# A change to a kernel

A Trainium2 kernel in Tile. Each change is traced through the code before it is run; then its result is given, and at the end why.

## The inputs

From the reference program:

~~~python
kernel_name = 'mk_flamingo_gated_d1_seqx_r4_b3d528'
~~~

The reference program's inputs, by name, type and shape:

~~~text
x: float32 [4, 512, 256]
ctx_1024: float32 [4, 512, 256]
g_xattn: float32 [1]
g_ffn: float32 [1]
L0_xattn_W_kv: float32 [256, 512]
L0_xattn_W_q: float32 [256, 256]
L0_xattn_W_proj: float32 [256, 256]
L0_xattn_b_proj: float32 [256]
L0_ffn_gate_w: float32 [8, 256]
L0_ffn_w_up: float32 [8, 768, 256]
L0_ffn_w_down: float32 [8, 256, 384]
L0_ffn_sg_gate: float32 [384, 256]
L0_ffn_sg_up: float32 [384, 256]
L0_ffn_sg_down: float32 [256, 384]
~~~

## The kernel

This version passes the check below. Parts that the changes do not touch are left out, as marked.

~~~python
from contextlib import ExitStack
from itertools import islice
import concourse.bass as bass
import concourse.tile as tile
from concourse import mybir
from concourse.masks import make_identity
from concourse._compat import with_exitstack
F32 = mybir.dt.float32
FR = mybir.dt.float32r
BF = mybir.dt.bfloat16
I32 = mybir.dt.int32
U32 = mybir.dt.uint32
AF = mybir.ActivationFunctionType
ALU = mybir.AluOpType
AX = mybir.AxisListType
ENG = mybir.EngineType
PSUM = bass.MemoryType.PSUM
DRAM = bass.MemoryType.DRAM
P = 128
B, S, D = 4, 512, 256
H, HD = 16, 16
NT = S // P
GH = 4
NG = H // GH
E, F = 8, 384
N = B * S
RG = N + P
ROWS = E * RG + P
NSLOT = (2 * N) // P + E - 1
# ... lines 30 to 45 stand in the diff
    ctx: ExitStack,
    tc: tile.TileContext,
    x: bass.AP,
    memT: bass.AP,
    g_x: bass.AP,
    g_f: bass.AP,
    wkv: bass.AP,
    wq: bass.AP,
    wp: bass.AP,
    bp: bass.AP,
    gateT: bass.AP,
    upT: bass.AP,
    dnT: bass.AP,
    sguT: bass.AP,
    sdT: bass.AP,
    out: bass.AP,
):
    nc = tc.nc
    class Light:
        def __init__(self, n=0):
            self.n = n
    class InOrder:
        def __init__(self, eng):
            self.eng = eng
        def __getattr__(self, name):
            f = getattr(self.eng, name)
# ... lines 72 to 77 left out
    acts, vecs, gps = InOrder(nc.scalar), InOrder(nc.vector), InOrder(nc.gpsimd)
    const = ctx.enter_context(tc.tile_pool(name="const", bufs=1))
    dram = ctx.enter_context(tc.tile_pool(name="dram", bufs=1, space=DRAM))
    psum = ctx.enter_context(tc.tile_pool(name="psum", bufs=2, space=PSUM))
    def bank(tag, name):
        return psum.tile([P, 512], F32, tag=tag, name=name, bufs=NB[tag])
    def split(hi, lo, src, spare=None):
        if spare is not None:
            scalar.copy(spare, src)
        scalar.copy(hi, src)
        if spare is not None:
            nc.gpsimd.tensor_tensor(lo, spare, hi.bitcast(F32), ALU.subtract)
        else:
            vector.tensor_tensor(lo, src, hi.bitcast(F32), ALU.subtract)
    def part(hi, lo, src, eng, act=None):
        (act or scalar).copy(hi, src)
        eng.tensor_tensor(lo, src, hi.bitcast(F32), ALU.subtract)
    def mm3(ps, lh, ll, rh, rl, n, pause=0):
# ... lines 96 to 102 left out
    def run(*gens):
        for g in gens:
            for _ in g:
                pass
    def chain(*gens):
        for g in gens:
            yield from g
    def idle(n):
        for _ in range(n):
            yield
    shx = ctx.enter_context(ExitStack())
    shp = shx.enter_context(tc.tile_pool(name="shp", bufs=1, side="right"))
    late = ExitStack()
    lp1 = late.enter_context(tc.tile_pool(name="lp1", bufs=1, side="right"))
    att = ExitStack()
    aw = att.enter_context(tc.tile_pool(name="aw", bufs=1))
    ap2 = att.enter_context(tc.tile_pool(name="ap2", bufs=2))
# ... lines 120 to 123 left out
    WU = 2 * 2 * F
    WD = 3 * D
    sh = shp.tile([P, WU + WD], FR, name="sh")
    sl = shp.tile([P, WU + WD], FR, name="sl")
    wh = aw.tile([P, 2, 3 * D], FR, name="wh")
    wl = aw.tile([P, 2, 3 * D], FR, name="wl")
    ph = lp1.tile([P, 2, D], FR, name="ph")
    pl = lp1.tile([P, 2, D], FR, name="pl")
    gh = lp1.tile([P, 2, E], FR, name="gh")
    gl = lp1.tile([P, 2, E], FR, name="gl")
    tg = const.tile([P, 2], F32, name="tg")
    tgx = tg[:, 0:1]
    tgf = tg[:, 1:2]
    tgb = lp1.tile([P, D], F32, name="tgb")
# ... lines 138 to 145 stand in the diff
    wait = mybir.DependencyInfo(mybir.DependencyClass.Sync, mybir.DependencyReason.DATA)
    def load_x(b):
        xt = lp1.tile([P, NT, D], F32, tag="xt", name=f"xt_{b}", bufs=3)
        for i in range(2):
            InOrder(nc.sync).dma_start(
                out=xt[:, 2 * i : 2 * i + 2, :], in_=x[b, i * HT : (i + 1) * HT].rearrange("(t p) d -> p t d", p=P)
            )
        xin[b] = xt
    def load_c(b):
        ch = aw.tile([P, 2, S], FR, tag="ch", name=f"ch_{b}")
        cl = aw.tile([P, 2, S], FR, tag="cl", name=f"cl_{b}")
        ct = aw.tile([P, 2, S], F32, tag="ct", name=f"ct_{b}")
        InOrder(nc.sync).dma_start(out=ct, in_=memT[b].rearrange("(c p) n -> p c n", p=P))
        cin[b] = ch, cl, ct
    def load_w(src, nm, eng=None):
        w = src.shape[1]
# ... lines 162 to 168 stand in the diff
            vecs.bn_stats(st[:, t, :], xs(t))
            if t:
                vecs.bn_aggr(mv[:, t - 1, :], st[:, t - 1, :])
            yield Light()
        vecs.bn_aggr(mv[:, NT - 1, :], st[:, NT - 1, :])
# ... lines 174 to 179 stand in the diff
        early[nm] = h, y
    def layernorm(xs, outs, nm, vec, pool):
        st = lp1.tile([P, NT, 6], F32, tag="ln_st", name=f"lnst_{nm}", bufs=2)
        mv = lp1.tile([P, NT, 2], F32, tag="ln_mv", name=f"lnmv_{nm}", bufs=LNB)
        for t in range(NT):
            vec.bn_stats(st[:, t, :], xs(t))
            vec.bn_aggr(mv[:, t, :], st[:, t, :])
        y = lp1.tile([P, NT], F32, tag="ln_y", name=f"lny_{nm}", bufs=LNB)
        pool.tensor_scalar(y, mv[:, :, 1], 1e-5, None, ALU.add)
        pool.tensor_tensor(y, y, mhalf.to_broadcast([P, NT]), ALU.pow)
        yield
        for t in range(NT):
            vec.tensor_scalar(outs(t), xs(t), mv[:, t, 0:1], y[:, t : t + 1], ALU.subtract, ALU.mult)
    def spare(nm, on):
        return ap2.tile([P, S], F32, tag="spare", name=f"spare_{nm}", bufs=3) if on else None
    def halves_of(hi, lo, src, nm, relief):
        if relief == 2:
            sp = spare(nm, True)
            acts.copy(sp, src)
            nc.gpsimd.tensor_copy(hi, sp)
            nc.gpsimd.tensor_tensor(lo, sp, hi.bitcast(F32), ALU.subtract)
            yield
        elif relief:
            sp = spare(nm, True)
            acts.copy(sp, src)
            acts.copy(hi, src)
            nc.gpsimd.tensor_tensor(lo, sp, hi.bitcast(F32), ALU.subtract)
            yield
        else:
# ... lines 209 to 224 stand in the diff
    for i in range(3):
        qst.append(aw.tile([P, 2, 2, S], FR, name=f"qst{i}"))
        kst.append(aw.tile([P, 2, S], FR, name=f"kst{i}"))
    def fill_stacks(i, eng):
        eng.memset(qst[i].bitcast(F32), 0.0)
        eng.memset(kst[i].bitcast(F32), 1.0)
    def fill_vext(i):
        gps.memset(vext[i][:, :, :, HD:32], 0.0)
        gps.memset(vext[i][:, :, :, HD : HD + 1], 1.0)
    def prep_c(b):
        ch, cl, ct = cin[b]
        for c in range(2):
            part(ch[:, c], cl[:, c], ct[:, c], nc.gpsimd, acts)
            yield Light()
# ... lines 239 to 247 stand in the diff
            yield Light(D_XN if t == NT - 1 else 0)
# ... lines 249 to 254 stand in the diff
        tl = aw.tile([P, 2, S], FR, tag="tl", name=f"tl_{b}")
        xtt[b] = th, tl
        yield from transposed(lambda t, c: xn[:, t, c * P : (c + 1) * P], th, tl, f"x{b}")
        yield D_LO
    def values(b):
        ch, cl, _ = cin[b]
        for t in range(NT):
            ps = bank("ms", f"v_{b}_{t}")
            yield from mm3(
# ... lines 264 to 271 left out
            acts.copy(vext[b % 2][:, t, :, 0:HD], ps[:, 0:D].rearrange("p (h d) -> p h d", d=HD))
            yield
    def heads(n, sides=(1, 0), pinned=None, queue=None):
        b, j = n // 2, n % 2
        for side in sides:
            hi, lo = cin[b][:2] if side else xtt[b]
            ps = bank("ms" if n else "st", f"p_{n}_{side}")
            c0 = side * D + j * P
            yield from mm3(
# ... lines 281 to 283 left out
                lambda c: hi[:, c, :],
                lambda c: lo[:, c, :],
# ... lines 286 to 288 left out
            hl = ap2.tile([P, 2, S], FR, tag="hl", name=f"hl_{n}_{side}")
            if pinned:
                part(hl[:, 0, :], hl[:, 1, :], ps, *pinned)
            else:
                yield from halves_of(hl[:, 0, :], hl[:, 1, :], ps, f"h{n}_{side}", RH[side] if n > 1 else 0)
            dd = dram.tile([8, 48, S], F32, name=f"dd_{n}_{side}")
# ... lines 295 to 297 left out
            written.add((n, side))
            yield
    def stack(gg, sides=(1, 0), queue=None):
# ... lines 301 to 303 left out
        for side in sides:
            src = dds[n, side][o : o + GH].rearrange("(i t) r n -> t r i n", t=2)
            for t in range(2):
                r = slice(64 * t, 64 * t + 48)
                (queue or nc.sync).dma_start(out=k[r] if side else q[r, :, t, :], in_=src[t])
    def maxima(groups):
        def finish(gg, mx):
            mps = bank("ms", f"mt_{gg}")
            tensor.transpose(mps[0 : GH * NT, 0:P], mx.rearrange("p h t -> p (h t)"), ident)
            mt = ap2.tile([GH * NT, P], FR, tag="mt", name=f"mtn_{gg}")
            acts.activation(mt, mps[0 : GH * NT, 0:P], AF.Copy, scale=-1.0)
            nc.sync.dma_start(out=qst[gg % 3].bitcast(F32)[P - 1 : P], in_=mt.bitcast(F32))
# ... lines 316 to 335 left out
        for _ in range(D_MT):
            yield
        finish(*prev)
    def exact(gg):
# ... lines 340 to 342 left out
            attns[b] = (lp1 if b % 2 else aw).tile([P, NT, D], F32, tag="attn", name=f"attn_{b}")
# ... lines 344 to 354 left out
        for kt in range(NT):
            et = ap2.tile([P, GH, S], F32, tag="et", name=f"et_{gg}_{kt}")
            for i in range(GH):
                u = NT * kt + i
                if gg > 0 and u == D_AVS:
                    state["avs"]()
                if gg > 0 and u == D_FIN:
                    state["fin"]()
                more = gg == B * NG - 1 or (gg == B * NG - 2 and kt >= 2)
                ps = bank("mx" if more and i % 2 else "st", f"st_{gg}_{kt}_{i}")
# ... lines 365 to 367 left out
                acts.activation(et[:, i, :], ps, AF.Exp, scale=0.25)
                if i == 1:
# ... lines 370 to 373 left out
                    elif gg > 0:
                        state["av"]()
# ... lines 376 to 379 left out
        def copy_av():
            av_s = ap2.tile([P, S], F32, tag="avs", name=f"avs_{gg}", bufs=1)
            acts.copy(av_s, av)
            state["av_s"] = av_s
        def fin():
            attn = attns[b]
            av_s = state["av_s"]
# ... lines 387 to 391 left out
            vecs.reciprocal(rc, pv[:, :, HD])
            vecs.tensor_tensor(
                attn[:, :, g * 64 : (g + 1) * 64].rearrange("p t (h d) -> p t h d", d=HD),
                pv[:, :, 0:HD].rearrange("p (t h) d -> p t h d", t=NT),
                rc.rearrange("p (t h) -> p t h", t=NT).unsqueeze(3).to_broadcast([P, NT, GH, HD]),
                ALU.mult,
            )
        state["av"] = last_av
# ... lines 400 to 413 stand in the diff
                ps[:, 0:D],
                lambda c: ah[:, c, t * P : (t + 1) * P],
                lambda c: al[:, c, t * P : (t + 1) * P],
# ... lines 417 to 441 stand in the diff
            lambda c: gh[:, c, :],
            lambda c: gl[:, c, :],
# ... lines 444 to 477 stand in the diff
                ALU.is_equal,
            )
        mb = lp1.tile([P, NT, E], BF, tag="mb", name=f"mb_{b}")
        small.tensor_tensor(mb, oh[:, :, 0, :], oh[:, :, 1, :], ALU.add)
        for t in range(NT):
            i = b * NT + t
            small.tensor_tensor(macc[:, i + 1, :], macc[:, i, :], mb[:, t, :], ALU.add)
        small.tensor_scalar(sm[:, 2, :], sm[:, 1, :], 1.0, None, ALU.add)
        yield Light(D_RK)
        rp = bank("ms", f"rk_{b}")
        tensor.matmul(rp[:, 0 : NT * E], tri, mb.rearrange("p t e -> p (t e)"), start=True, stop=False)
        tensor.matmul(
            rp[:, 0 : NT * E],
            ones_bf,
            macc[:, b * NT : (b + 1) * NT, :].rearrange("p t e -> p (t e)"),
            start=False,
# ... lines 494 to 516 stand in the diff
                    out=rows_d,
                    out_offset=bass.IndirectOffsetOnAxis(ap=di[:, t, c : c + 1].bitcast(U32), axis=0),
                    in_=ent[:, t, c, :],
                    in_offset=None,
                    bounds_check=ROWS - 1,
                    oob_is_err=True,
                )
                tc.add_manual_dep(i.ins, state["pad"].ins.name, wait, reason="rows are filled once the pads lie there")
                tc.declare_no_dep(i.ins, group="rows", reason="no two scatters write the same row")
                tc.add_to_no_dep_group("rows", i.ins)
                scatters.append(i)
    def slot_table():
# ... lines 529 to 556 stand in the diff
    vecs.memset(ones_bf, 1.0)
    ones_w = lp1.tile([P, S], BF, tag="ls", name="ones_w")
    vecs.memset(ones_w, 1.0)
    ps = bank("ms", "warm")
    for _ in range(WARM):
        tensor.matmul(ps[:, 0:P], ones_bf, ones_bf, start=True, stop=True)
    load_x(0)
# ... lines 564 to 570 left out
    sync.dma_start(out=tg[:, 0:1], in_=g_x.rearrange("(o c) -> o c", o=1).to_broadcast([P, 1]))
    sync.dma_start(out=tg[:, 1:2], in_=g_f.rearrange("(o c) -> o c", o=1).to_broadcast([P, 1]))
    sync.dma_start(out=tgb, in_=bp.rearrange("(o c) -> o c", o=1).to_broadcast([P, D]))
    fill_stacks(0, gps)
    xt = xin[0]
    xn = aw.tile([P, NT, D], F32, tag="xn", name="xn_0")
    ln = layernorm(lambda t: xt[:, t, :], lambda t: xn[:, t, :], "a0", vecs, gps)
    next(ln)
    part(wh[:, :, wk], wl[:, :, wk], stk, vecs, acts)
    run(ln)
    ch, cl, ct = cin[0]
    for c in range(2):
        part(ch[:, c], cl[:, c], ct[:, c], gps, acts)
    part(wh[:, :, wq_], wl[:, :, wq_], stq, vecs, acts)
    th = aw.tile([P, 2, S], FR, tag="th", name="th_0")
    tl = aw.tile([P, 2, S], FR, tag="tl", name="tl_0")
    xtt[0] = th, tl
    for c in range(2):
        ps = bank("ms", f"tp_x0_{c}")
        for t in range(NT):
            tensor.transpose(ps[:, t * P : (t + 1) * P], xn[:, t, c * P : (c + 1) * P], ident)
        part(th[:, c], tl[:, c], ps, vecs, acts)
    run(heads(0, (1,), (vecs, acts), sync), heads(0, (0,), (vecs, acts), sync))
    stack(0, (1, 0), sync)
    ps = bank("ms", "warm")
    for _ in range(WARM2):
        tensor.matmul(ps, ones_bf, ones_w, start=True, stop=True)
    fill_stacks(1, gps)
    acts.activation(tg, tg, AF.Tanh)
    part(wh[:, :, wv], wl[:, :, wv], stv, vecs, acts)
    vecs.tensor_scalar(tgb, tgb, tgx, None, ALU.mult)
    run(moments(lambda t: xin[1][:, t, :], "a1"))
# ... lines 603 to 607 left out
    run(moments(lambda t: xin[2][:, t, :], "a2"))
# ... lines 609 to 616 left out
    slots = lp1.tile([1, NSLOT, E], F32, name="slots")
    gps.iota(
        slots, pattern=[[1, NSLOT], [0, E]], base=0, channel_multiplier=0, allow_small_or_imprecise_dtypes=True
# ... lines 620 to 622 left out
    def rest_of_start():
        stp, stg = load_w(wp, "p"), load_w(gateT, "g")
# ... lines 625 to 642 left out
    def shared_weights():
        pieces = [(sguT, c * P, k * F, F) for c in range(2) for k in range(2)]
# ... lines 645 to 647 left out
        for src, r, c, w in pieces + [(None, 0, 0, 0)]:
            if src is not None:
                st = ap2.tile([P, F], F32, tag="sst", name=f"sst_{o}")
# ... lines 651 to 658 left out
    class Turns:
        def __init__(self):
            self.now, self.open, self.chains, self.credit = 0, None, [], 0
        def add(self, *gens, first=False):
            c = [chain(*gens), self.now, first]
            self.chains.insert(0 if first else len(self.chains), c)
            return c
        def turn(self, rest=False):
            self.now += 1
            self.credit = min(self.credit + RATE, CAP)
            due = [c for c in self.chains if c[1] <= self.now and (c[2] or not rest)]
            if self.open:
                due = [self.open]
            while due and self.credit > 0:
                self.credit -= self.take(due.pop(0))
                if self.open:
                    break
        def take(self, c):
            r = next(c[0], "end")
            light = isinstance(r, Light)
            if light:
                r = r.n
            self.open = c if r is True else None
            if isinstance(r, str):
                self.chains.remove(c)
            else:
                c[1] = self.now + 1 + (0 if r is True else r or 0)
            return COST if light else 1
        def finish(self, c):
            while c in self.chains:
                self.take(self.open or c)
    turns = Turns()
    first = turns.add(values(0), heads(1))
    m = maxima(range(B * NG))
    for k in range(LEAD):
        next(m)
        turns.turn()
    turns.finish(first)
    load_c(1)
    stack(2)
    posts = [post(b) for b in range(B)]
    pending = []
    def until(u):
        while turns.now < u:
            yield Light(u - turns.now - 1)
    later = [g for b in range(B - 1) for g in (until(LEAD + NG * NT * NT * (b + 1) + D_SIDE), posts[b])]
    side = turns.add(rest_of_start(), shared_weights(), *later)
    for gg in range(B * NG):
        b, g = gg // NG, gg % NG
        if g == 0:
            if b + 1 < B:
                pc = turns.add(prep_c(b + 1), first=True)
                u = LEAD + NT * NT * gg
                px = turns.add(prep_x(b + 1), heads(2 * b + 2), first=True)
                pv = turns.add(until(u + U_V), values(b + 1), until(u + U_H), heads(2 * b + 3))
        for k, _ in enumerate(exact(gg)):
            next(m, None)
            turns.turn(REST[k % NT])
            if pending and (pending[0] // 2, 0) in written:
                stack(pending.pop(0))
        if g == 3:
            if b + 1 < B:
                turns.finish(pc)
                turns.finish(px)
                turns.finish(pv)
            if b + 1 == B:
                turns.finish(side)
            if b + 2 < B:
                load_c(b + 2)
                if b:
                    load_x(b + 2)
        if gg + 3 < B * NG:
            pending.append(gg + 3)
    class Item:
        pass
# ... lines 734 to 746 stand in the diff
                def w(t, c):
                    o = (2 * c + k) * F + f * P
                    return t[:, o : o + P]
                run(mm3(
                    ps[:, k * HT : (k + 1) * HT],
                    lambda c: w(sh, c),
                    lambda c: w(sl, c),
                    lambda c: it.xs[:, 0, c, :],
# ... lines 755 to 772 stand in the diff
                yp[:, 0:D],
                lambda f: it.fh[:, f, t * P : (t + 1) * P],
                lambda f: it.fl[:, f, t * P : (t + 1) * P],
                lambda f: sh[:, WU + f * D : WU + (f + 1) * D],
# ... lines 777 to 787 stand in the diff
        it.nm = f"r{s}"
        def load_():
            r0 = nc.values_load(meta[0:1, s : s + 1], engines=[ENG.SP], min_val=0, max_val=ROWS - P, skip_runtime_bounds_check_because="slot_table() keeps it in range")
            it.ent = fp.tile([P, 2], F32, tag="ent", name=f"ent_{it.nm}", bufs=6)
            i = nc.sync.dma_start(out=it.ent, in_=rows_d[bass.ds(r0, P), :])
            for j in scatters:
                tc.add_manual_dep(i.ins, j.ins.name, wait, reason="the list is complete")
            it.xg = fp.tile([P, D], F32, tag="xg", name=f"xg_{it.nm}", bufs=3)
            nc.gpsimd.indirect_dma_start(
# ... lines 797 to 799 left out
                in_offset=bass.IndirectOffsetOnAxis(ap=it.ent[:, 0:1].bitcast(U32), axis=0),
                bounds_check=RG - 1,
                oob_is_err=True,
            )
        def expert():
            it.e = nc.values_load(
                meta[0:1, NSLOT + s : NSLOT + s + 1],
# ... lines 807 to 809 left out
                skip_runtime_bounds_check_because="slot_table() keeps it in range",
            )
        def turn():
            tp = bank("ms", f"xt_{it.nm}")
            for c in range(2):
                tensor.transpose(tp[:, c * P : (c + 1) * P], it.xg[:, c * P : (c + 1) * P], ident)
            it.gx = shp.tile([P, 2, D], FR, tag="xs", name=f"gx_{it.nm}", bufs=2)
            split(it.gx[:, 0, :], it.gx[:, 1, :], tp[:, 0:D])
        def dyn(w, o, n):
            return w[:, bass.ds(it.e, 1), o : o + n].rearrange("p a f -> p (a f)")
        it.load = load_
        it.expert = expert
        it.turn = turn
        it.xh = lambda c: it.gx[:, 0, c * P : (c + 1) * P]
# ... lines 824 to 830 stand in the diff
            scalar.activation(y0, yp[:, D : 2 * D], AF.Copy, scale=it.ent[:, 1:2])
            vector.scalar_tensor_tensor(ys, yp[:, 0:D], it.ent[:, 1:2], y0, ALU.mult, ALU.add)
            nc.gpsimd.indirect_dma_start(
                out=out,
                out_offset=bass.IndirectOffsetOnAxis(ap=it.ent[:, 0:1].bitcast(U32), axis=0),
                in_=ys,
                in_offset=None,
                bounds_check=RG - 1,
                oob_is_err=True,
                compute_op=ALU.add,
            )
        it.store = store
        return it
    def up(it):
        gp = bank("mx", f"g_{it.nm}")
        upp = bank("st", f"u_{it.nm}")
        for ps, k in ((gp, 0), (upp, 1)):
            run(mm3(ps[:, 0:F], it.xh, it.xl, lambda c: it.uh(c, k), lambda c: it.ul(c, k), 2))
        it.gu = gp, upp
    def gate(it):
        gp, upp = it.gu
        sg = fp.tile([P, F], F32, tag="sg", name=f"sg_{it.nm}")
        scalar.activation(sg, gp[:, 0:F], AF.Silu)
        it.hh = fp.tile([P, F], F32, tag="hh", name=f"hh_{it.nm}")
        vector.tensor_tensor(it.hh, sg, upp[:, 0:F], ALU.mult)
    def turn_h(it):
        tp = bank("ms", f"h_{it.nm}")
        for f in range(3):
            tensor.transpose(tp[:, f * P : (f + 1) * P], it.hh[:, f * P : (f + 1) * P], ident)
        it.fh = fp.tile([P, F], FR, tag="fh", name=f"fh_{it.nm}")
        it.fl = fp.tile([P, F], FR, tag="fl", name=f"fl_{it.nm}")
        split(it.fh, it.fl, tp[:, 0:F])
    def down(it):
        yp = bank("av", f"y_{it.nm}")
        for f in range(3):
            fs = slice(f * P, (f + 1) * P)
            tensor.matmul(yp, it.fh[:, fs], it.dw(f, 2), start=(f == 0), stop=(f == 2))
            if f < 2:
                tensor.matmul(yp[:, 0:D], it.fl[:, fs], it.dw(f, 1), start=False, stop=False)
                if f == 1:
# ... lines 871 to 883 stand in the diff
    ew = ctx.enter_context(tc.tile_pool(name="ew", bufs=1, reuse_waits="tile"))
# ... lines 885 to 909 stand in the diff
            f = {"up": up, "gate": gate, "turn_h": turn_h, "down": down}.get(what)
            if f is None:
# ... lines 912 to 950 stand in the diff
                ("turn_h", 0),
                ("load", 3),
                ("turn", 2),
                ("up", 1),
                ("gate", 1),
                ("expert", 2),
                ("down", 0),
            ):
                if i + k < hi:
                    routed(what, i + k)
    slots_of(0, FEW)
    rows = nc.values_load(meta[0:1, 2 * NSLOT : 2 * NSLOT + 1], min_val=0, max_val=NSLOT, skip_runtime_bounds_check_because="slot_table() keeps it in range")
    with tc.If(rows > FEW):
        slots_of(FEW, NSLOT)
def layout(inputs):
    import numpy as np
    n = {k: np.asarray(v) for k, v in inputs.items()}
    return {
# ... lines 969 to 977 left out
        "upT": n["L0_ffn_w_up"].transpose(2, 0, 1),
        "dnT": n["L0_ffn_w_down"].transpose(0, 2, 1),
# ... lines 980 to 982 left out
def kernel(**inputs):
    import numpy as np
    import concourse.bacc as bacc
    from concourse.bass_utils import run_bass_kernel_spmd
    nc = bacc.Bacc("TRN2", target_bir_lowering=False, num_devices=1)
    arrays, args = {}, []
    for name, a in layout(inputs).items():
        a = np.ascontiguousarray(a)
        arrays[f"in_{name}_dram"] = a
        args.append(nc.dram_tensor(f"in_{name}_dram", a.shape, mybir.dt.from_np(a.dtype), kind="ExternalInput").ap())
    args.append(nc.dram_tensor("out_0_dram", (RG, D), F32, kind="ExternalOutput").ap())
# ... lines 994 to 996 left out
    return r.results[0]["out_0_dram"][:N].reshape(B, S, D)
~~~

## The check

Each version is built for the chip and then run in the instruction-level simulator with its race detector on. The run must end, and the outputs must be finite and agree with the reference within bounds. A version can fail by a data race, a semaphore race, a deadlock, NaN or inf, wrong values, a read of memory that it has not written, or a refusal by the build. The simulator fills memory that was never written with NaN and refuses most reads of bytes that still belong to an earlier tile. Tile gives a tile its slot at its first write; tiles of one tag take their slots in the order in which the code first writes them, while other ready work may be reordered; a deadlock over slots is found when the kernel is built.

## Change 1, to the kernel above

~~~diff
--- before.py
+++ after.py
@@ -30,16 +30,17 @@
 HT = S // 2
 NB = {"mx": 2, "st": 3, "av": 1, "ms": 2}
 LEAD = 25
-STG = 5
+STG = 3
+SHARED = (0, 1, 3, 2)
 RC = (0, 0)
 RH = (1, 0)
-TAIL = [2, 0, 2, 2, 2, 2, 1, 0, 0, 0, 0, 0, 1, 1, 1, 1, 1, 1, 0, 1, 1]
 TURN = 3
 LNB = 4
 WARM = 60
 WARM2 = 40
 D_POW, D_XN, D_LO, D_RK, D_MT, D_AVS, D_FIN, D_SIDE, D_LT, D_SW, U_V, U_H, RATE, COST, CAP = 2, 1, 3, 4, 2, 3, 5, 6, 2, 2, 34, 46, 1.1, 0.4, 1.5
 REST = (0, 0, 0, 0)
+D_CV = 0
 FEW = (2 * N) // P + E // 2
 @with_exitstack
 def kernel_body(
@@ -138,8 +139,7 @@
     meta = const.tile([1, 2 * NSLOT + 1], I32, name="meta")
     rows_d = dram.tile([ROWS, 2], F32, name="rows_d")
     xn_d = dram.tile([RG, D], F32, name="xn_d")
-    xt_d = [dram.tile([P, 2, 2, S], F32, name=f"xt_d{b}") for b in range(B)]
-    x1_d = [dram.tile([P, NT, D], F32, name=f"x1_d{b}") for b in range(B)]
+    xt_d = [dram.tile([P, 2, 2, S], F32, name=f"xt_d{b}") for b in range(B - 1)]
     state, early, written = {}, {}, set()
     xin, cin, xtt, attns, dds = {}, {}, {}, {}, {}
     scatters = []
@@ -162,7 +162,7 @@
         st = ap2.tile([P, 2, D], F32, tag="spare", name=f"w_{nm}", bufs=3)
         InOrder(eng or nc.sync).dma_start(out=st[:, :, :w], in_=src.rearrange("(c p) f -> p c f", p=P))
         return st[:, :, :w]
-    def moments(xs, nm):
+    def moments(xs, nm, plain=False):
         st = lp1.tile([P, NT, 6], F32, tag="ln_st", name=f"lnst_{nm}", bufs=2)
         mv = lp1.tile([P, NT, 2], F32, tag="ln_mv", name=f"lnmv_{nm}", bufs=LNB)
         for t in range(NT):
@@ -174,6 +174,9 @@
         y = lp1.tile([P, NT], F32, tag="ln_y", name=f"lny_{nm}", bufs=LNB)
         gps.tensor_scalar(y, mv[:, :, 1], 1e-5, None, ALU.add)
         gps.tensor_tensor(y, y, mhalf.to_broadcast([P, NT]), ALU.pow)
+        if plain:
+            early[nm] = mv, y
+            return
         h = lp1.tile([P, NT], F32, tag="ln_h", name=f"lnh_{nm}", bufs=LNB)
         gps.tensor_tensor(h, mv[:, :, 0], y, ALU.mult)
         gps.tensor_scalar(h, h, -1.0, None, ALU.mult)
@@ -209,16 +212,21 @@
             acts.copy(hi, src)
             yield True
             vecs.tensor_tensor(lo, src, hi.bitcast(F32), ALU.subtract)
-    def transposed(src, hi, lo, nm, paced=True):
+    def transposed(src, hi, lo, nm, both=False):
+        banks = []
         for c in range(2):
             ps = bank("ms", f"tp_{nm}_{c}")
             for t in range(NT):
                 tensor.transpose(ps[:, t * P : (t + 1) * P], src(t, c), ident)
-            if paced:
+            if both:
+                acts.copy(hi[:, c, :], ps)
+                banks.append(ps)
+            else:
                 yield from halves_of(hi[:, c, :], lo[:, c, :], ps, f"{nm}_{c}", RC[c])
-            else:
-                split(hi[:, c, :], lo[:, c, :], ps)
-                yield
+        if both:
+            yield True
+            for c in range(2):
+                vecs.tensor_tensor(lo[:, c, :], banks[c], hi[:, c, :].bitcast(F32), ALU.subtract)
     vext, qst, kst = [], [], []
     for i in range(2):
         vext.append(aw.tile([P, NT, H, 32], F32, name=f"vext{i}"))
@@ -239,9 +247,6 @@
     def shift(b):
         gps.tensor_tensor(xin[b], xin[b], tgb.unsqueeze(1).to_broadcast([P, NT, D]), ALU.add)
     def norm(xs, outs, nm):
-        if nm not in early:
-            yield from moments(xs, nm)
-            yield Light(D_POW)
         h, y = early[nm]
         for t in range(NT):
             acts.activation(outs(t), xs(t), AF.Identity, bias=h[:, t : t + 1], scale=y[:, t : t + 1])
@@ -249,6 +254,9 @@
     def prep_x(b):
         xt = xin[b]
         xn = aw.tile([P, NT, D], F32, tag="xn", name=f"xn_{b}")
+        if f"a{b}" not in early:
+            yield from moments(lambda t: xt[:, t, :], f"a{b}")
+            yield Light(D_POW)
         yield from norm(lambda t: xt[:, t, :], lambda t: xn[:, t, :], f"a{b}")
         nc.gpsimd.tensor_tensor(xt, xt, tgb.unsqueeze(1).to_broadcast([P, NT, D]), ALU.add)
         th = aw.tile([P, 2, S], FR, tag="th", name=f"th_{b}")
@@ -400,14 +408,15 @@
         state["avs"] = copy_av
         state["fin"] = fin
     def post(b):
-        relief = b < B - 1
-        acts_, vecs_ = (acts, vecs) if relief else (scalar, vector)
+        last = b == B - 1
         attn = attns[b]
         x1 = xin[b]
         ah = lp1.tile([P, 2, S], FR, tag="ah", name=f"ah_{b}")
         al = lp1.tile([P, 2, S], FR, tag="al", name=f"al_{b}")
-        yield from transposed(lambda t, c: attn[:, t, c * P : (c + 1) * P], ah, al, f"o{b}", relief)
-        yield D_LO
+        yield from transposed(lambda t, c: attn[:, t, c * P : (c + 1) * P], ah, al, f"o{b}", last)
+        yield Light(D_LO)
+        rt = lp1.tile([P, NT, D], F32, tag="rt", name=f"rt_{b}")
+        mo = moments(lambda t: x1[:, t, :], f"f{b}", last)
         for t in range(NT):
             ps = bank("ms", f"o_{b}_{t}")
             yield from mm3(
@@ -417,25 +426,33 @@
                 lambda c: ph[:, c, :],
                 lambda c: pl[:, c, :],
                 2,
-                3,
+                0 if last else 3,
             )
-            vecs_.scalar_tensor_tensor(x1[:, t, :], ps[:, 0:D], tgx, x1[:, t, :], ALU.mult, ALU.add)
+            vecs.scalar_tensor_tensor(x1[:, t, :], ps[:, 0:D], tgx, x1[:, t, :], ALU.mult, ALU.add)
+            if last:
+                next(mo)
             yield
-        nc.sync.dma_start(out=x1_d[b], in_=x1)
-        rt = lp1.tile([P, NT, D], F32, tag="rt", name=f"rt_{b}")
-        if relief:
+        nc.sync.dma_start(out=out[b * S : (b + 1) * S, :].rearrange("(t p) d -> p t d", p=P), in_=x1)
+        yield from mo
+        yield Light(D_POW)
+        if last:
+            mv, y = early[f"f{b}"]
+            for t in range(NT):
+                vecs.tensor_scalar(rt[:, t, :], x1[:, t, :], mv[:, t, 0:1], y[:, t : t + 1], ALU.subtract, ALU.mult)
+                if t % 2:
+                    yield Light()
+        else:
             yield from norm(lambda t: x1[:, t, :], lambda t: rt[:, t, :], f"f{b}")
-        else:
-            run(layernorm(lambda t: x1[:, t, :], lambda t: rt[:, t, :], f"f{b}", vector, nc.gpsimd))
         nc.sync.dma_start(out=xn_d[b * S : (b + 1) * S, :].rearrange("(t p) d -> p t d", p=P), in_=rt)
         ent = lp1.tile([P, NT, 2, 2], F32, tag="ent", name=f"ent_{b}")
         nc.gpsimd.iota(ent.bitcast(I32)[:, :, :, 0], pattern=[[P, NT], [0, 2]], base=b * S, channel_multiplier=1)
-        if not relief:
-            yield
         xh = lp1.tile([P, 2, 2, S], FR, tag="xh", name=f"xh_{b}")
-        yield from transposed(lambda t, c: rt[:, t, c * P : (c + 1) * P], xh[:, 0], xh[:, 1], f"f{b}", relief)
-        nc.sync.dma_start(out=xt_d[b], in_=xh.bitcast(F32))
-        yield D_LO
+        yield from transposed(lambda t, c: rt[:, t, c * P : (c + 1) * P], xh[:, 0], xh[:, 1], f"f{b}", last)
+        if last:
+            state["xh"] = xh
+        else:
+            nc.sync.dma_start(out=xt_d[b], in_=xh.bitcast(F32))
+        yield Light(D_LO)
         ps = bank("ms", f"lg_{b}")
         yield from mm3(
             ps[0:E, :],
@@ -444,34 +461,34 @@
             lambda c: xh[:, 0, c, :],
             lambda c: xh[:, 1, c, :],
             2,
-            2,
+            0 if last else 2,
         )
         ls = lp1.tile([E, S], F32, tag="ls", name=f"ls_{b}")
-        acts_.copy(ls, ps[0:E, :])
-        yield D_LT
+        acts.copy(ls, ps[0:E, :])
+        yield Light(D_LT)
         lt = bank("ms", f"lt_{b}")
         for t in range(NT):
             tensor.transpose(lt[:, t * E : (t + 1) * E], ls[:, t * P : (t + 1) * P], ident[0:E, 0:E])
         lg = lp1.tile([P, NT, E], F32, tag="lg", name=f"lgs_{b}")
-        vecs_.tensor_copy(lg.rearrange("p t e -> p (t e)"), lt[:, 0 : NT * E])
-        small = nc.gpsimd if relief else vector
+        vecs.tensor_copy(lg.rearrange("p t e -> p (t e)"), lt[:, 0 : NT * E])
+        small = vecs if last else nc.gpsimd
         v8 = lp1.tile([P, NT, 8], F32, tag="v8", name=f"v8_{b}")
         i8 = lp1.tile([P, NT, 8], U32, tag="i8", name=f"i8_{b}")
         for t in range(NT):
-            vecs_.max(v8[:, t, :], lg[:, t, :])
+            vecs.max(v8[:, t, :], lg[:, t, :])
         yield Light()
         for t in range(NT):
-            vecs_.max_index(i8[:, t, :], v8[:, t, :], lg[:, t, :])
+            vecs.max_index(i8[:, t, :], v8[:, t, :], lg[:, t, :])
         sm = lp1.tile([P, 3, NT], F32, tag="sm", name=f"sm_{b}")
         small.tensor_tensor(sm[:, 0, :], v8[:, :, 1], v8[:, :, 0], ALU.subtract)
         yield Light()
         ix = lp1.tile([P, NT, 2], F32, tag="ix", name=f"ix_{b}")
-        vecs_.tensor_copy(ix, i8[:, :, 0:2])
-        acts_.activation(sm[:, 1, :], sm[:, 0, :], AF.Exp)
+        vecs.tensor_copy(ix, i8[:, :, 0:2])
+        acts.activation(sm[:, 1, :], sm[:, 0, :], AF.Exp)
         yield Light()
         oh = lp1.tile([P, NT, 2, E], F32, tag="oh", name=f"oh_{b}")
         for c in range(2):
-            vecs_.tensor_tensor(
+            vecs.tensor_tensor(
                 oh[:, :, c, :],
                 iota8.unsqueeze(1).to_broadcast([P, NT, E]),
                 ix[:, :, c].unsqueeze(2).to_broadcast([P, NT, E]),
@@ -494,23 +511,23 @@
             stop=True,
         )
         rk = lp1.tile([P, NT, E], F32, tag="rk", name=f"rks_{b}")
-        vecs_.tensor_tensor(
+        vecs.tensor_tensor(
             rk,
             rp[:, 0 : NT * E].rearrange("p (t e) -> p t e", e=E),
             ebase.unsqueeze(1).to_broadcast([P, NT, E]),
             ALU.add,
         )
-        vecs_.reciprocal(sm[:, 0, :], sm[:, 2, :])
+        vecs.reciprocal(sm[:, 0, :], sm[:, 2, :])
         yield
         small.tensor_scalar(ent[:, :, 0, 1], sm[:, 0, :], tgf, None, ALU.mult)
         small.tensor_tensor(ent[:, :, 1, 1], ent[:, :, 0, 1], sm[:, 1, :], ALU.mult)
-        vecs_.tensor_tensor(oh, oh, rk.unsqueeze(2).to_broadcast([P, NT, 2, E]), ALU.mult)
+        vecs.tensor_tensor(oh, oh, rk.unsqueeze(2).to_broadcast([P, NT, 2, E]), ALU.mult)
         yield Light()
         df = lp1.tile([P, NT, 2], F32, tag="df", name=f"df_{b}")
-        vecs_.tensor_reduce(df, oh, AX.X, ALU.add)
+        vecs.tensor_reduce(df, oh, AX.X, ALU.add)
         yield Light()
         di = lp1.tile([P, NT, 2], I32, tag="di", name=f"di_{b}")
-        vecs_.tensor_copy(di, df)
+        vecs.tensor_copy(di, df)
         for t in range(NT):
             for c in range(2):
                 i = nc.gpsimd.indirect_dma_start(
@@ -529,28 +546,28 @@
         cp = bank("ms", "cnt")
         tensor.matmul(cp[:, 0:E], ones_bf, macc[:, B * NT, :], start=True, stop=True)
         ci = lp1.tile([1, E], I32, name="ci")
-        vector.tensor_scalar(ci, cp[0:1, 0:E], float(P - 1), None, ALU.add)
+        vecs.tensor_scalar(ci, cp[0:1, 0:E], float(P - 1), None, ALU.add)
         cj = lp1.tile([1, E], I32, name="cj")
-        vector.tensor_scalar(cj, ci, 7, None, ALU.logical_shift_right)
+        vecs.tensor_scalar(cj, ci, 7, None, ALU.logical_shift_right)
         nt = lp1.tile([1, E], F32, name="nt")
-        vector.tensor_copy(nt, cj)
+        vecs.tensor_copy(nt, cj)
         cum = lp1.tile([1, E], F32, name="cum")
-        vector.tensor_copy(cum, nt)
+        vecs.tensor_copy(cum, nt)
         for e in range(1, E):
-            vector.tensor_tensor(cum[:, e : e + 1], cum[:, e - 1 : e], nt[:, e : e + 1], ALU.add)
+            vecs.tensor_tensor(cum[:, e : e + 1], cum[:, e - 1 : e], nt[:, e : e + 1], ALU.add)
         done = lp1.tile([1, NSLOT, E], F32, name="done")
-        vector.tensor_tensor(done, cum.unsqueeze(1).to_broadcast([1, NSLOT, E]), slots, ALU.is_le)
+        vecs.tensor_tensor(done, cum.unsqueeze(1).to_broadcast([1, NSLOT, E]), slots, ALU.is_le)
         es = lp1.tile([1, NSLOT], F32, name="es")
-        vector.tensor_reduce(es, done, AX.X, ALU.add)
-        vector.tensor_tensor(done, done, nt.unsqueeze(1).to_broadcast([1, NSLOT, E]), ALU.mult)
+        vecs.tensor_reduce(es, done, AX.X, ALU.add)
+        vecs.tensor_tensor(done, done, nt.unsqueeze(1).to_broadcast([1, NSLOT, E]), ALU.mult)
         sb = lp1.tile([1, NSLOT], F32, name="sb")
-        vector.tensor_reduce(sb, done, AX.X, ALU.add)
-        vector.tensor_tensor(sb, slots[:, :, 0], sb, ALU.subtract)
-        vector.tensor_scalar(sb, sb, float(P), None, ALU.mult)
-        vector.scalar_tensor_tensor(sb, es, float(RG), sb, ALU.mult, ALU.add)
-        vector.tensor_scalar(meta[:, 0:NSLOT], sb, float(E * RG), None, ALU.min)
-        vector.tensor_copy(meta[:, 2 * NSLOT : 2 * NSLOT + 1], cum[:, E - 1 : E])
-        vector.tensor_scalar(meta[:, NSLOT : 2 * NSLOT], es, float(E - 1), None, ALU.min)
+        vecs.tensor_reduce(sb, done, AX.X, ALU.add)
+        vecs.tensor_tensor(sb, slots[:, :, 0], sb, ALU.subtract)
+        vecs.tensor_scalar(sb, sb, float(P), None, ALU.mult)
+        vecs.scalar_tensor_tensor(sb, es, float(RG), sb, ALU.mult, ALU.add)
+        vecs.tensor_scalar(meta[:, 0:NSLOT], sb, float(E * RG), None, ALU.min)
+        vecs.tensor_copy(meta[:, 2 * NSLOT : 2 * NSLOT + 1], cum[:, E - 1 : E])
+        vecs.tensor_scalar(meta[:, NSLOT : 2 * NSLOT], es, float(E - 1), None, ALU.min)
         yield
     wk, wv, wq_ = slice(D, 2 * D), slice(2 * D, 3 * D), slice(0, D)
     ones_bf = const.tile([P, P], BF, name="ones_bf")
@@ -734,13 +751,15 @@
     def half_item(b, h):
         it = Item()
         it.nm = f"{b}{h}"
+        it.direct = b == B - 1
         it.ps = {}
         tok = slice(h * HT, (h + 1) * HT)
         def load_():
-            it.xs = shp.tile([P, 2, 2, HT], FR, tag="xs", name=f"xs_{it.nm}", bufs=2)
-            nc.sync.dma_start(out=it.xs.bitcast(F32), in_=xt_d[b][:, :, :, tok])
-            it.x1 = shp.tile([P, 2, D], F32, tag="x1s", name=f"x1s_{it.nm}", bufs=2)
-            nc.sync.dma_start(out=it.x1, in_=x1_d[b][:, 2 * h : 2 * h + 2, :])
+            if it.direct:
+                it.xs = state["xh"][:, :, :, tok]
+            else:
+                it.xs = shp.tile([P, 2, 2, HT], FR, tag="xs", name=f"xs_{it.nm}", bufs=2)
+                nc.sync.dma_start(out=it.xs.bitcast(F32), in_=xt_d[b][:, :, :, tok])
         def up_(f):
             ps = bank("st", f"gu_{it.nm}_{f}")
             for k in range(2):
@@ -755,18 +774,20 @@
                     lambda c: it.xs[:, 1, c, :],
                     2,
                 ))
+                if k == 0:
+                    yield
             it.ps[f] = ps
         def gate_(f):
             ps = it.ps.pop(f)
+            sg = fp.tile([P, HT], F32, tag="sg", name=f"sg_{it.nm}_{f}")
+            acts.activation(sg, ps[:, 0:HT], AF.Silu)
+            it.hh = fp.tile([P, HT], F32, tag="hh", name=f"hh_{it.nm}_{f}")
+            vecs.tensor_tensor(it.hh, sg, ps[:, HT : 2 * HT], ALU.mult)
+        def parts_(f):
             if f == 0:
                 it.fh = fp.tile([P, 3, HT], FR, tag="fh", name=f"fh_{it.nm}")
                 it.fl = fp.tile([P, 3, HT], FR, tag="fl", name=f"fl_{it.nm}")
-            sg = fp.tile([P, HT], F32, tag="sg", name=f"sg_{it.nm}_{f}")
-            scalar.activation(sg, ps[:, 0:HT], AF.Silu)
-            hh = fp.tile([P, HT], F32, tag="hh", name=f"hh_{it.nm}_{f}")
-            vector.tensor_tensor(hh, sg, ps[:, HT : 2 * HT], ALU.mult)
-            scalar.copy(it.fh[:, f, :], hh)
-            vector.tensor_tensor(it.fl[:, f, :], hh, it.fh[:, f, :].bitcast(F32), ALU.subtract)
+            part(it.fh[:, f, :], it.fl[:, f, :], it.hh, vecs, acts)
         def down_(t):
             yp = bank("mx", f"ys_{it.nm}_{t}")
             run(mm3(
@@ -777,11 +798,15 @@
                 lambda f: sl[:, WU + f * D : WU + (f + 1) * D],
                 3,
             ))
-            vector.scalar_tensor_tensor(it.x1[:, t, :], yp[:, 0:D], tgf, it.x1[:, t, :], ALU.mult, ALU.add)
+            if t == 0:
+                it.y = shp.tile([P, 2, D], F32, tag="x1s", name=f"y_{it.nm}", bufs=2)
+            acts.activation(it.y[:, t, :], yp[:, 0:D], AF.Copy, scale=tgf)
             if t == 1:
                 o = b * S + h * HT
-                nc.sync.dma_start(out=out[o : o + HT, :].rearrange("(t p) d -> p t d", p=P), in_=it.x1)
-        it.load, it.up, it.gate, it.down = load_, up_, gate_, down_
+                nc.gpsimd.dma_start(
+                    out=out[o : o + HT, :].rearrange("(t p) d -> p t d", p=P), in_=it.y, accum_op=ALU.add
+                )
+        it.load, it.up, it.gate, it.parts, it.down = load_, up_, gate_, parts_, down_
         return it
     def routed_item(s):
         it = Item()
@@ -824,7 +849,7 @@
         it.xl = lambda c: it.gx[:, 1, c * P : (c + 1) * P]
         it.uh = lambda c, k: dyn(uh, (2 * c + k) * F, F)
         it.ul = lambda c, k: dyn(ul, (2 * c + k) * F, F)
-        it.dw = lambda f, n: dw[:, bass.ds(it.e, 1), f, 0:n, :].rearrange("p a n d -> p (a n d)")
+        it.dw = lambda f, n: state["dw"][:, bass.ds(it.e, 1), f, 0:n, :].rearrange("p a n d -> p (a n d)")
         def store(yp):
             yy = shp.tile([P, 2, D], F32, tag="x1s", name=f"yy_{it.nm}", bufs=2)
             y0, ys = yy[:, 0, :], yy[:, 1, :]
@@ -871,13 +896,13 @@
                     fs = slice(2 * P, 3 * P)
                     tensor.matmul(yp[:, 0:D], it.fl[:, fs], it.dw(2, 1), start=False, stop=False)
         it.store(yp)
-    halves = [half_item(b, h) for b in range(B) for h in range(2)]
+    halves = [half_item(b, h) for b in SHARED for h in range(2)]
     items = [routed_item(s) for s in range(NSLOT)]
     halves[0].load()
     halves[1].load()
-    halves[0].up(0)
+    run(halves[0].up(0))
     state["av"]()
-    halves[0].up(1)
+    run(halves[0].up(1))
     state["avs"]()
     state["fin"]()
     att.close()
@@ -885,25 +910,44 @@
     fp = ctx.enter_context(tc.tile_pool(name="fp", bufs=2, reuse_waits="tile"))
     uh = ew.tile([P, E, WU], FR, name="uh")
     ul = ew.tile([P, E, WU], FR, name="ul")
-    def pieces(kind):
-        for e in range(E):
-            for o in range(0, WU, F) if kind == "up" else range(3):
-                st = fp.tile([P, F], F32, tag="stg", name=f"st_{kind}{e}_{o}", bufs=STG)
-                state["turn"] = (state.get("turn", 0) + 1) % TURN
-                eng = nc.gpsimd if state["turn"] == 0 else vector
+    staged = []
+    def stage(kind, e, c):
+        st = fp.tile([P, 2 * F], F32, tag="stg", name=f"st_{kind}{e}{c}", bufs=STG)
+        if kind == "up":
+            nc.sync.dma_start(out=st, in_=upT[c * P : (c + 1) * P, e, :])
+        else:
+            nc.sync.dma_start(
+                out=st.rearrange("p (f d) -> p f d", d=D), in_=dnT[e].rearrange("(f p) d -> p f d", p=P)
+            )
+        staged.append(st)
+    def convert(kinds):
+        todo = list(kinds)
+        n = 0
+        for i in range(STG - 1):
+            stage(*todo[i])
+        for i, (kind, e, c) in enumerate(todo):
+            yield Light(D_CV)
+            if i + STG - 1 < len(todo):
+                if todo[i + STG - 1][0] == "down":
+                    yield from until_dw()
+                stage(*todo[i + STG - 1])
+            st = staged[i]
+            for k in range(2 if kind == "up" else 3):
+                w = F if kind == "up" else D
+                src = st[:, k * w : (k + 1) * w]
                 if kind == "up":
-                    c, k = o // (2 * F), o % (2 * F)
-                    nc.sync.dma_start(out=st, in_=upT[c * P : (c + 1) * P, e, k : k + F])
-                    part(uh[:, e, o : o + F], ul[:, e, o : o + F], st, eng)
+                    o = (2 * c + k) * F
+                    hi, lo = uh[:, e, o : o + F], ul[:, e, o : o + F]
                 else:
-                    nc.sync.dma_start(out=st[:, :D], in_=dnT[e, o * P : (o + 1) * P, :])
-                    part(dw[:, e, o, 0, :], dw[:, e, o, 1, :], st[:, :D], eng)
-                yield
-    halves[0].gate(0)
-    halves[0].gate(1)
-    tail = chain(posts[B - 1], slot_table())
-    conv = pieces("up")
-    done = set()
+                    hi, lo = state["dw"][:, e, k, 0, :], state["dw"][:, e, k, 1, :]
+                acts.copy(hi, src)
+                yield Light()
+                n += 1
+                eng = nc.gpsimd if n % TURN == 0 and not state.get("busy") else vecs
+                eng.tensor_tensor(lo, src, hi.bitcast(F32), ALU.subtract)
+    def until_dw():
+        while "dw" not in state:
+            yield Light()
     def routed(what, j):
         if 0 <= j < len(items) and (what, j) not in done:
             done.add((what, j))
@@ -912,39 +956,56 @@
                 getattr(items[j], what)()
             else:
                 f(items[j])
+    done = set()
+    def first_slots():
+        for k in range(3):
+            routed("load", k)
+            yield Light()
+    halves[0].gate(0)
+    turns.credit = 0
+    last = turns.add(posts[B - 1], slot_table(), first_slots(), first=True)
+    ups = [("up", e, c) for e in range(E) for c in range(2)]
+    conv = turns.add(convert(ups + [("down", e, 0) for e in range(E)]))
     units = []
     for i in range(len(halves) + 1):
         if i < len(halves):
             units += [(i, "up", f) for f in range(3)]
         if i:
             units += [(i - 1, "down", t) for t in range(2)]
-    for step, (i, what, j) in enumerate(units[2:]):
+    direct = [i for i, it in enumerate(halves) if it.direct]
+    halves[0].parts(0)
+    halves[0].gate(1)
+    behind = 0, 1
+    for i, what, j in units[2:]:
         it = halves[i]
         if what == "up":
-            it.up(j)
+            if j == 0 and it.direct:
+                while "xh" not in state:
+                    turns.take(turns.open or last)
+            if j == 0 and i > 1 and it.direct:
+                it.load()
+            for _ in it.up(j):
+                turns.turn()
+            halves[behind[0]].parts(behind[1])
             it.gate(j)
-            if j == 0 and i >= 1 and i + 1 < len(halves):
+            behind = i, j
+            if j == 0 and i >= 1 and i + 1 < len(halves) and not halves[i + 1].direct:
                 halves[i + 1].load()
         else:
+            if behind == (i, 2):
+                it.parts(2)
+                behind = None
             it.down(j)
-        for _ in range(TAIL[step] if step < len(TAIL) else 0):
-            with tc.high_priority():
-                next(tail, None)
-        if step == len(TAIL):
-            run(tail)
+        turns.turn()
+        if (i, what, j) == (direct[-1], "up", 2):
+            turns.finish(last)
             late.close()
             dwp = ctx.enter_context(tc.tile_pool(name="dwp", bufs=1, reuse_waits="tile", side="right"))
-            dw = dwp.tile([P, E, 3, 2, D], FR, name="dw")
-            conv = chain(conv, pieces("down"))
-            with tc.high_priority():
-                for k in range(3):
-                    routed("load", k)
+            state["dw"] = dwp.tile([P, E, 3, 2, D], FR, name="dw")
         if (i, what, j) == (len(halves) - 1, "up", 2):
             routed("expert", 0)
             routed("turn", 0)
-        for _ in islice(conv, 2):
-            pass
-    run(conv)
+    turns.finish(conv)
     def slots_of(lo, hi):
         for i in range(lo - 3, hi):
             for what, k in (
~~~

### Trace

1. Hunks in order.
- Constants: `STG` 5→3, new `SHARED`, `D_CV`; `TAIL` gone.
- DRAM: `x1_d` gone, `xt_d` has three entries.
- `moments` gains `plain`, which stores `mv, y` and makes no `ln_h` tile.
- `transposed` swaps `paced` for `both`, which holds two "ms" banks.
- `norm` loses its own moments; `prep_x` takes them over.
- `post`: the ordered `acts` and `vecs` for every batch, x1 written to `out`, `state["xh"]` for b=3, moments interleaved with the projection for b=3.
- `slot_table`: `vector` becomes `vecs`.
- `half_item`: direct xs, `up_` becomes a generator, `parts_` split from `gate_`, tag "x1s" holds `y`, an accumulating DMA goes to `out`.
- `it.dw` reads `state["dw"]`.
- Weight staging: [P, 768] tiles, a `convert` chain in `Turns`.
- Tail loop: driven by `turns.turn()`.

2. `moments`, last batch. Does `next(mo)` after each projection read x1 too early? At t=0, `scalar_tensor_tensor` writes x1[:,0], then `bn_stats(st[:,0])` runs and yields. At t=1, `bn_stats` of 1 and `bn_aggr` of 0; at t=3, stats 3 and aggr 2. Then `yield from mo` runs `bn_aggr(mv[:, 3])`, y, and sets `early["f3"] = mv, y`. The reader unpacks `mv, y = early[f"f{b}"]` and subtracts and multiplies. For b<3, `mo` runs whole and leaves `h, y` for `norm`. For "a3", `prep_x` tests `early`; a1 and a2 were made at the start. Every key precedes its reader.

3. `transposed(both=True)`: two "ms" banks of two are held across `yield True`. Can anything ask for a third in between? `yield True` sets `self.open`, so `turn` runs only that chain next. The main loop meanwhile emits `up` ("st"), `down` ("mx"), `parts` and `gate`. The first main-loop "ms" user is `routed("turn", 0)`, at (7, up, 2), after `turns.finish(last)` at (5, up, 2). The waiting loop also uses `turns.open or last`. No cycle over "ms".

4. Shared order. `halves` is b0,b0,b1,b1,b3,b3,b2,b2, `direct` = [4, 5]. Loads: 0 and 1 before the loop; (1,up,0) loads 2; (2,up,0) loads 3; (3,up,0) and (4,up,0) skip; (5,up,0) loads 6; (6,up,0) loads 7. Items 4 and 5 call `it.load()` before their own up(0), after the `while "xh" not in state` loop. Slot reuse in "xs": 2 takes 0's slot after up(0,2); 6 takes 2's after up(2,2). `xt_d[2]` exists and post(2) was finished through `turns.finish(side)`; `xt_d[3]` is never indexed.

5. Does `late.close()` cut off xh? It runs right after (5,up,2), the last matmul on `state["xh"]`, whose `it.xs` view is the tile itself. The downs read `fh`, `fl`, `sh`, `sl` and `tgf`. The list chain, including `first_slots`, is finished first, and `dw` opens after, so its first writes wait on lp1's releases, all of whose accessors are already emitted.

6. `behind` by hand. Before the loop: gate(0), parts(0), gate(1), so hh holds (0,1). At (0,up,2): up, parts(0,1), gate(2). At (1,up,0): parts(0,2), gate. (1,up,2) ends with behind (1,2); (0,down,0) does not match i=0, and (0,2) was split already. At the end, (7,down,0) meets behind == (7,2), splits, then sets None; only a down follows. `fh` at parts(0) of item 2 occurs at (2,up,1), after both downs of item 0: two slots suffice. "hh" has at most one tile pending.

7. `up_` as a generator: `yield` after k=0 lets the chain emit matmuls in other banks. The k=1 group starts in the same bank after group k=0 is complete, so clearing bits there costs no partial sum. Before the loop `run(halves[0].up(0))` drains it; `it.ps[f] = ps` precedes `gate(f)`. "st" never holds more than three.

8. `convert`: 24 pieces. Two staged first; trip 0 stages piece 2 in the third slot; trip 1 stages piece 3 in piece 0's slot, after piece 0's subtracts are emitted. Trip 14 would stage piece 16, a down, and yields in `until_dw` until `state["dw"]` exists. Trip 23 stages nothing. `turn` visits a chain once per call, so the stall cannot spin; `turns.finish(conv)` comes after dw is set. Shapes: `upT[c*P:(c+1)*P, e, :]` is [128, 768]; halves k go to (2c+k)·384, as before. dnT's three 256-wide blocks match `dw[:, e, k]`. `state.get("busy")` is simply falsy.

9. Space at the late peak, bytes per partition: ew 2·49152 = 98304; dwp 49152; shp 18432+8192+4096 = 30720; fp: stg 9216, sg 3072, hh 3072, fh 6144, fl 6144, xg 3072, ent about 192 = 30912. Sum 209088 against about 212,800, leaving about 3,700 for const. Printed const entries (ones_bf 256, meta 316, tg 8) plus identity 512 stay near 1.1 KB; the rest is left out. lp1 in dwp's place: 44160 for its large tiles, about 4.9 KB of small ones, also under 49152. The total cannot be closed fully; it appears to fit.

10. `out`: x1 is stored by a sync DMA, then `accum_op=ALU.add` from GpSimd, then the routed scatter-adds. The Trainium skill's DMA page says accumulation belongs to GpSimd's software path, and that an accumulate must wait for an earlier DMA on the same bytes. Is there such a wait? All go through the same `out` tensor, and Tile orders overlapping accesses; the former version likewise stored `out` plainly and then scatter-added with no manual edge. For b=3 the x1 store is emitted in post(3) before xh exists, so before items 4 and 5. Each half touches rows of its own, each named once. `it.y` [P,2,256] matches the view.

11. Operands: `acts.activation(..., AF.Copy, scale=tgf)` reads PSUM with a [P,1] scale, as the routed store does. `small = vecs` does plain tensor_tensor in SBUF. The value is x1 + tgf·y, unchanged in meaning.

12. `vecs` and `acts` impose code order. Could an ordered instruction wait on a slot released later in code? Steps 3, 6, 7 and 8 found every release emitted ahead of the reuse. `first_slots` uses three "xg" slots and three of six "ent"; `routed` skips repeats through `done`, bound before the chain starts.

13. Weighing: no fault found. The riskiest new access is the accumulating DMA on `out`; the x1 store emitted earlier on the same tensor, ordered by Tile, closes it. The remaining doubt is the tight SBUF sum and the left-out lines. The forecast is a pass.

Verdict before the run: it passes the check (chance of passing: 78 in 100).

### Result

The version passed the check.

## Why change 1 passed

A near version read memory that it had not written, or went out of bounds:

~~~text
RuntimeError: Attempt to read data for sbuf tensor fh_21_4482 (id: 428) accessed memory that's potentially conflicting with
  - fh_31_4277 (line 788, id: 403)
~~~

From that version to this one:

~~~diff
--- before.py
+++ after.py
@@ -993,4 +993,7 @@
                 halves[i + 1].load()
         else:
+            if behind == (i, 2):
+                it.parts(2)
+                behind = None
             it.down(j)
         turns.turn()
~~~

The easiest place to break was the last third of the last item. With one split pending behind each `gate`, the loop splits it at the next up: `halves[behind[0]].parts(behind[1])`. For items 0 to 6 the third part is split at the next item's up 0. Item 7 (b=2, h=1, named 21) has no next up. After (7, up, 2) `behind` is (7, 2); the two downs of item 6 do not match, and at (7, down, 0) `if behind == (i, 2):` runs `it.parts(2)` before `it.down(j)`.

The near version lacks those lines, so `fh[:, 2, :]` and `fl[:, 2, :]` of item 7 are never written, while `down_` reads `it.fh[:, f, t * P : (t + 1) * P]` for three f. `fh` has two slots, so item 7 takes the slot of item 5, which is b=3, h=1. The message names exactly that pair: `fh_21_4482` read over bytes of `fh_31_4277`.

The rule, stated by the check: most reads of bytes that still belong to an earlier tile are refused. The code decides that the write is missing.

The trace in hindsight. The forecast was right. Step 6 decided it: "(7,down,0) meets behind == (7,2), splits, then sets None" is the flush that the near version lacks. Its two-slot count for `fh` also fits the pair in the message.

Recounted: 24 pieces, stall at trip 14, 209088 bytes with about 3,700 left, 44160 for lp1's large tiles.

Step 13 ranked the accumulating DMA on `out` as the riskiest access, though the neighbouring failure lay in step 6. Step 9 rested on left-out const tiles, and step 10 on Tile ordering the accesses to `out`. The pass settles the fit in space and, for the simulator, that order. The order of those DMAs on a chip: not run.

To carry over. When a loop is changed so that one stage trails by a step, run it by hand past the last producer and check that the final pending piece is written before its consumer reads the whole tile.
